# A change to a kernel

A Trainium2 kernel in raw Bass. Each change is traced through the code before it is run; then its result is given, and at the end why.

## The inputs

The reference program's inputs, by name, type and shape:

~~~text
L0_attn_x: float32 [16, 512, 256]
L0_attn_ln1_g: float32 [256]
L0_attn_ln1_b: float32 [256]
L0_attn_ln2_g: float32 [256]
L0_attn_ln2_b: float32 [256]
L0_attn_W_qkv: float32 [256, 768]
L0_attn_W_O: float32 [256, 256]
L0_attn_b_O: float32 [256]
L0_attn_W_ug: float32 [256, 384]
L0_attn_b_ug: float32 [384]
L0_attn_B_w: float32 [256, 128]
L0_attn_A: float32 [128]
L0_attn_C_w: float32 [128, 256]
L0_attn_mlp_W1: float32 [256, 1024]
L0_attn_mlp_b1: float32 [1024]
L0_attn_mlp_W2: float32 [1024, 256]
L0_attn_mlp_b2: float32 [256]
L0_ffn_gate_w: float32 [256, 8]
L0_ffn_dense_1_w: float32 [8, 1024, 256]
L0_ffn_dense_1_b: float32 [8, 1024]
L0_ffn_dense_2_w: float32 [8, 256, 512]
L0_ffn_dense_2_b: float32 [8, 256]
L0_c: float32 [16, 256]
L0_wmod: float32 [256, 1536]
~~~

## The kernel

This version passes the check below. Parts that the changes do not touch are left out, as marked.

~~~python
import math
from contextlib import ExitStack
import concourse.bass as bass
from concourse import mybir
ALU = mybir.AluOpType
ACT = mybir.ActivationFunctionType
AX = mybir.AxisListType
F32 = mybir.dt.float32
F16 = mybir.dt.float16
BF16 = mybir.dt.bfloat16
I32 = mybir.dt.int32
U32 = mybir.dt.uint32
P = 128
D = 256
KD = D // P
L = 512
TT = L // P
WIN = 64
NW = L // WIN
H = 16
DH = D // H
PAIRS = H // 2
# ... lines 23 to 38 left out
        self.sem, self.per = sem, per
    def at(self, i, n):
        return max(i * self.per + n, 0) if isinstance(i, int) else i * self.per + n
# ... lines 42 to 48 left out
    def counter(self, name, per=1):
        return Counter(self.ctx.enter_context(self.nc.semaphore(self.phase + name)), per)
# ... lines 51 to 84 left out
    pe.matmul(out, lhs[0], rhs[1], start=False, stop=False)
    return pe.matmul(out, lhs[1], rhs[0], start=False, stop=stop)
class Startup:
    def __init__(self, nc, ctx, din, w, scratch, out, n_rows, banks):
        self.din, self.w, self.scratch, self.out, self.n_rows, self.pm = din, w, scratch, out, n_rows, banks
        self.NB = din["cT"].shape[2]
        self.jobs = [
            (w["qk"], din["Wqk"], None), (w["v"], din["Wv"], None), (w["drive"], din["Bw"], din["Wu"]),
            (w["g"], din["Wg"], None), (w["o"], din["WO"], None), (w["c"], din["Cw"], None),
            (w["w1"], din["W1"], None), (w["w2"], din["W2"], None), (w["gate"], din["gate_w"], None),
        ]
        self.rows = [(w["bg3"], din["b_g"]), (w["bo3"], din["b_O"]), (w["b23"], din["mlp_b2"])]
        m = Memory(nc, ctx, "setup_")
        self.stage = [m.sb(f"stage{j}", [P, dst[0].shape[1], dst[0].shape[2]]) for j, (dst, _, _) in enumerate(self.jobs)]
        self.added = m.sb("added", [P, KD, S])
        self.wmod = m.sb("wmod", [P, KD, 6 * D])
        self.cT = m.sb("cT", [P, KD, self.NB])
        self.th = m.sb("th", [P, KD, self.NB])
        self.sc = m.sb("sc", [P, KD, self.NB])
        self.mod = m.sb("mod", [self.NB, 6 * D])
        self.sgn = m.sb("sgn", [self.NB, D])
        self.neg = m.sb("neg", [self.NB, D])
        self.maskg = m.sb("maskg", [P, 2, 4])
        self.blank = m.sb("blank", [P, BLANK, 2])
        self.zeros = m.sb("zeros", [P, ROWS // P, 2 * D])
        self.brow = m.sb("brow", [1, 3, D])
        self.parts = m.sb("parts", [1, 3, 3, D], BF16)
        self.c_in = m.counter("c_in")
        self.b_in = m.counter("b_in")
        self.v_in = m.counter("v_in")
        self.c_made = m.counter("c_made")
        self.mod_mm = m.counter("mod_mm")
        self.mod_sb = m.counter("mod_sb")
        self.mod_out = m.counter("mod_out")
# ... lines 119 to 125 stand in the diff
        self.bparts = m.counter("bparts")
        self.bsplit = m.counter("bsplit")
        self.blanked = m.counter("blanked")
        self.blank_out = m.counter("blank_out")
        self.job_in = [m.counter(f"job_in{j}") for j in range(5)]
        self.group = [0, 1, 2, 3, 3, 3, 4, 4, 4]
        self.mod_in = [m.counter(f"mod_in{n}") for n in range(3)]
    def arrived(self, eng, j):
        eng.wait_ge(self.job_in[self.group[j]].sem, (16, 16, 32, 48, 48)[self.group[j]])
    def load_modulation(self, act):
        act.dma_start(self.cT[:], self.din["cT"]).then_inc(self.c_in.sem, 16)
        src = self.din["wmod"].rearrange("(k p) n -> p k n", p=P)
        for n in range(3):
            act.dma_start(self.wmod[:, :, n * 512:(n + 1) * 512], src[:, :, n * 512:(n + 1) * 512]
                          ).then_inc(self.mod_in[n].sem, 16)
    def load_job(self, sp, j):
        _, src, plus = self.jobs[j]
        sp.dma_start(self.stage[j][:], src.rearrange("(k p) n -> p k n", p=P)).then_inc(self.job_in[self.group[j]].sem, 16)
        if plus is not None:
            sp.dma_start(self.added[:], plus.rearrange("(k p) n -> p k n", p=P)).then_inc(self.job_in[self.group[j]].sem, 16)
    def load_vectors(self, sp):
        w, din = self.w, self.din
        for dst, src in ((w["g1"], din["ln1_g"]), (w["b1"], din["ln1_b"]), (w["bu"], din["b_u"]), (w["A"], din["A"]),
                         (w["g2"], din["ln2_g"]), (w["b2"], din["ln2_b"]), (w["mb1"], din["mlp_b1"])):
            sp.dma_start(dst[:], src).then_inc(self.v_in.sem, 16)
        for j, (_, b) in enumerate(self.rows):
            sp.dma_start(self.brow[:, j, :], b.rearrange("(a n) -> a n", a=1)).then_inc(self.b_in.sem, 16)
    def store_shift_and_scale(self, sp):
        sp.wait_ge(self.mod_sb.sem, 2)
        sp.dma_start(self.scratch["mod"][:, 0:2 * D], self.mod[:, 0:2 * D]).then_inc(self.mod_out.sem, 16)
    def store_rest(self, sp):
        sp.wait_ge(self.mod_sb.sem, 13)
        sp.dma_start(self.scratch["mod"][:, 2 * D:], self.mod[:, 2 * D:]).then_inc(self.mod_out.sem, 16)
# ... lines 159 to 163 left out
    def copy_constants(self, sp):
        sp.wait_ge(self.bparts.sem, 1)
        for name in ("twoI", "maskq", "pick"):
            sp.dma_start(self.w[name][WIN:P], self.w[name][0:WIN]).then_inc(self.b_in.sem, 16)
# ... lines 168 to 178 left out
    def high_part(self, act, j):
# ... lines 180 to 184 left out
        act.copy(dst[0][:], self.stage[j][:]).then_inc(self.high.sem, 1)
# ... lines 186 to 189 left out
    def modulation(self, pe):
        pe.wait_ge(self.c_made.sem, 3)
        for n in range(3):
            pe.wait_ge(self.mod_in[n].sem, 16)
            for k in range(KD):
                last = pe.matmul(self.pm[n][0:self.NB, :], self.sc[:, k, :], self.wmod[:, k, n * 512:(n + 1) * 512],
                                 start=(k == 0), stop=(k == KD - 1))
            last.then_inc(self.mod_mm.sem, 1)
    def silu(self, dve):
        dve.wait_ge(self.c_made.sem, 1)
        dve.scalar_tensor_tensor(out=self.sc[:], in0=self.th[:], scalar=1.0, in1=self.cT[:], op0=ALU.add,
                                 op1=ALU.mult).then_inc(self.c_made.sem, 1)
        dve.wait_ge(self.c_made.sem, 2)
        dve.tensor_scalar(self.sc[:], self.sc[:], 0.5, None, ALU.mult).then_inc(self.c_made.sem, 1)
    def copy_modulation(self, dve, n):
        dve.wait_ge(self.mod_mm.sem, n + 1)
        dve.tensor_copy(self.mod[:, n * 512:(n + 1) * 512], self.pm[n][0:self.NB, :]).then_inc(self.mod_sb.sem, 1)
    def raise_scale(self, dve, half, done):
        scale_ = self.mod[:, (3 * half + 1) * D:(3 * half + 2) * D]
        dve.wait_ge(self.mod_sb.sem, done)
        dve.tensor_scalar(scale_, scale_, 1.0, None, ALU.add).then_inc(self.mod_sb.sem, 1)
    def floor_gate(self, dve, half, done):
        gate_ = self.mod[:, (3 * half + 2) * D:(3 * half + 3) * D]
        dve.wait_ge(self.mod_sb.sem, done)
        dve.tensor_scalar(self.sgn[:], gate_, 0.0, 2.0, ALU.is_ge, ALU.mult).then_inc(self.mod_sb.sem, 1)
        dve.tensor_scalar(self.neg[:], gate_, -1.0, None, ALU.mult).then_inc(self.mod_sb.sem, 1)
        dve.wait_ge(self.mod_sb.sem, done + 2)
        dve.scalar_tensor_tensor(out=gate_, in0=self.neg[:], scalar=0.25, in1=gate_, op0=ALU.max,
                                 op1=ALU.max).then_inc(self.mod_sb.sem, 1)
        dve.wait_ge(self.mod_sb.sem, done + 3)
        dve.scalar_tensor_tensor(out=gate_, in0=self.sgn[:], scalar=-1.0, in1=gate_, op0=ALU.add,
                                 op1=ALU.mult).then_inc(self.mod_sb.sem, 1)
    def first_modulation(self, dve):
        self.copy_modulation(dve, 0)
        self.raise_scale(dve, 0, 1)
    def other_modulation(self, dve):
        self.floor_gate(dve, 0, 4)
        self.raise_scale(dve, 1, 8)
        self.floor_gate(dve, 1, 9)
    def add_drive(self, dve):
        src = self.stage[2]
# ... lines 231 to 237 stand in the diff
        for part in range(2):
            dve.tensor_scalar(self.w["nc"][part][:], self.w["c"][part][:], -1.0, None, ALU.mult
                              ).then_inc(self.shaped.sem, 1)
    def split_rows(self, pool):
        pool.wait_ge(self.b_in.sem, 48)
        for q in range(3):
            pool.tensor_copy(self.parts[:, :, q, :], self.brow[:]).then_inc(self.bparts.sem, 1)
            pool.wait_ge(self.bparts.sem, 2 * q + 1)
            if q < 2:
                pool.tensor_tensor(self.brow[:], self.brow[:], self.parts[:, :, q, :], ALU.subtract
                                   ).then_inc(self.bparts.sem, 1)
                pool.wait_ge(self.bparts.sem, 2 * q + 2)
    def constants(self, pool):
        n = 0
        def step(ins):
            nonlocal n
            n += 1
            ins.then_inc(self.filled.sem, 1)
            pool.wait_ge(self.filled.sem, n)
        step(pool.memset(self.w["identf"][:], 1.0))
        step(pool.affine_select(out=self.w["identf"][:], in_=self.w["identf"][:], compare_op=ALU.is_equal, fill=0.0,
                                base=0, pattern=[[-1, P]], channel_multiplier=1))
        for name in ("identb", "identh"):
            step(pool.tensor_copy(self.w[name][:], self.w["identf"][:]))
        pool.sem_inc(self.made.sem, 1)
        step(pool.memset(self.maskg[:], 1.0))
        for par in range(2):
            v = self.maskg[:, par, :]
            step(pool.affine_select(out=v, in_=v, compare_op=ALU.is_ge, fill=0.0, base=-DH * par,
# ... lines 267 to 273 stand in the diff
            step(pool.memset(self.w[name][:], 0.0))
        step(pool.tensor_copy(self.w["twoI"][0:WIN, 0:WIN], self.w["identf"][0:WIN, 0:WIN]))
        step(pool.tensor_copy(self.w["twoI"][0:WIN, WIN:P], self.w["identf"][0:WIN, 0:WIN]))
        for var in range(2):
            v = self.w["maskq"][0:WIN, var, :, :]
            step(pool.affine_select(out=v, in_=v, compare_op=ALU.is_gt, fill=MASKED, base=0,
                                    pattern=[[0, 4], [1, P]], channel_multiplier=-1))
            step(pool.affine_select(out=v, in_=v, compare_op=ALU.is_ge, fill=MASKED, base=WIN,
                                    pattern=[[0, 4], [-1, P]], channel_multiplier=1))
            if var == 1:
                step(pool.affine_select(out=v, in_=v, compare_op=ALU.is_ge, fill=MASKED, base=-WIN,
                                        pattern=[[0, 4], [1, P]], channel_multiplier=0))
        step(pool.memset(self.w["pick"][:], -1.0))
        step(pool.affine_select(out=self.w["pick"][:], in_=self.w["pick"][:], compare_op=ALU.is_equal, fill=0.0,
                                base=0, pattern=[[-1, 4], [0, P]], channel_multiplier=1))
        step(pool.memset(self.w["before"][:], 1.0))
        step(pool.affine_select(out=self.w["before"][:], in_=self.w["before"][:], compare_op=ALU.is_gt, fill=0.0,
                                base=0, pattern=[[1, P]], channel_multiplier=-1))
        step(pool.memset(self.w["ones"][:], 1.0))
        for name in ("xTh", "xTl"):
            step(pool.memset(self.w[name][:, :, 0:WIN], 0.0))
        step(pool.memset(self.w["Kz"][:].bitcast(F32), 0.0))
        step(pool.memset(self.w["mx"][:], 0.0))
        step(pool.memset(self.w["halfone"][:], 0.0))
        for a in range(2):
            step(pool.memset(self.w["halfone"][:, a, DH * a:DH * a + DH], 1.0))
        step(pool.memset(self.w["V"][:], 0.0))
        pool.sem_inc(self.made.sem, 1)
    def blanks(self, pool):
        pool.memset(self.zeros[:], 0.0).then_inc(self.blanked.sem, 1)
        pool.memset(self.blank[:], 0.0).then_inc(self.blanked.sem, 1)
        pool.wait_ge(self.blanked.sem, 2)
        pool.iota(self.blank[:, :, 0:1].bitcast(I32), pattern=[[0, BLANK // ROWS], [1, ROWS]], base=self.n_rows,
                  channel_multiplier=0).then_inc(self.blanked.sem, 1)
def mixer(nc, din, w, keep, scratch, out, NB):
    with ExitStack() as ctx:
        m = Memory(nc, ctx, "mixer_")
        x = m.sb("x", [P, TT, D])
        shsc = m.sb("shsc", [P, 2, D])
        nrm, x1 = keep["nrm"], keep["x1"]
        h = m.sb("h", [P, TT, D])
        hres = m.sb("hres", [P, TT, D])
        stats = m.sb("stats", [P, 2 * TT, 6])
        mv = m.sb("mv", [P, 2 * TT, 2])
        ve = m.sb("ve", [P, 2 * TT])
        rs = m.sb("rs", [P, 2 * TT])
        nt = m.sb("nt", [P, 2 * TT])
        off = m.sb("off", [P, TT])
        xTf = m.sb("xTf", [P, KD, L])
        Qh = m.sb("Qh", [P, 2, NW, 2, WIN], F16)
        Ql = m.sb("Ql", [P, 2, NW, 2, WIN], F16)
        xTh, xTl, V, mx = (w[n] for n in ("xTh", "xTl", "V", "mx"))
        Kt = m.sb("Kt", [P, 2, 2, L], F16)
        Kz = w["Kz"]
        drv = m.sb("drv", [P, L])
        st = m.sb("st", [P, L])
        sth = m.sb("sth", [P, L], F16)
        stl = m.sb("stl", [P, L], F16)
        prob = m.sb("prob", [P, 2, PAIRS * P])
        rden = m.sb("rden", [P, 2, KD, WIN])
        on = m.sb("on", [P, 2, KD, WIN])
        oTh = m.sb("oTh", [P, 2, L], F16)
        oTl = m.sb("oTl", [P, 2, L], F16)
        mix = m.sb("mix", [P, TT, D])
        sc = m.ps("sc", [P, 4, 512])
        pj = m.ps("pj", [P, 2, 512])
        pv = m.ps("pv", [P, 512])
        pm = m.ps("pm", [P, 512])
        maxT = pm[:, 0:P // 2].bitcast(BF16)
# ... lines 343 to 350 stand in the diff
        s_moments = m.counter("s_moments", 16)
        x1_moments = m.counter("x1_moments", 8)
        n1_sb = m.counter("n1_sb", TT)
        n1_out, x1_out, n1_in = keep["n1_out"], keep["x1_out"], keep["n1_in"]
        s_seed = m.counter("s_seed", 2 * SEED)
        s_rstd = m.counter("s_rstd", 2 * NEWTON + SHIFT)
        s_norm0 = m.counter("s_norm0", 4)
        s_h = m.counter("s_h", 2)
        s_norm1 = m.counter("s_norm1", 4)
        h_kept = m.counter("h_kept", 16)
        xT_mm = m.counter("xT_mm", 2)
        xT_f = m.counter("xT_f", 2)
        xT_hi = m.counter("xT_hi", 2)
        xT_lo = m.counter("xT_lo", 2)
        q_mm = m.counter("q_mm", 2)
        q_hi = m.counter("q_hi", 4)
        q_lo = m.counter("q_lo", 4)
        k_mm = m.counter("k_mm", 2)
# ... lines 369 to 376 stand in the diff
        st_hi = m.counter("st_hi", 1)
        st_lo = m.counter("st_lo", 1)
        q_scores = m.counter("q_scores", 2 * NW)
        maxed = m.counter("maxed", NW)
        maxT_mm = m.counter("maxT_mm", NW)
        maxT_sb = m.counter("maxT_sb", NW)
        k_scores = m.counter("k_scores", NW)
        exped = m.counter("exped", NW)
        pv_mm = m.counter("pv_mm", NW)
        recip = m.counter("recip", NW)
        o_norm = m.counter("o_norm", NW)
        oT_hi = m.counter("oT_hi", NW)
        oT_lo = m.counter("oT_lo", NW)
        gate_mm = m.counter("gate_mm", 2)
        out_mm = m.counter("out_mm", TT)
        gate_sb = m.counter("gate_sb", 2)
        gated = m.counter("gated", TT)
        mixed = m.counter("mixed", TT)
        x1_sb = m.counter("x1_sb", TT)
        gate_out = m.counter("gate_out", 16 * TT)
        h_first = m.counter("h_first")
        start = Startup(nc, ctx, din, w, scratch, out, NB * L, [pm[:], pv[:], sc[:, 3, :]])
        block = ctx.enter_context(nc.Block(no_gpsimd_drain=True))
        pvT = [bank[:, 0:2 * KD * WIN].rearrange("p (v g q) -> p v g q", v=2, g=KD) for bank in (pv, pj[:, 1, :])]
        steps = range(NW + 3)
        NORMS = {2: (5, 6), 3: (7,), NW: (8,)}
        def by_window(ap):
            return ap.rearrange("p (n q) -> p n q", n=NW)
        def loop(eng, body):
            body(0, False)
            with eng.Fori(1, NB - 1) as b:
                body(b, False)
            body(NB - 1, True)
        @block.sync
        def _(sp):
            def load(b):
                load_x(b)
                load_modulation(b)
            def load_tile(b, t):
                sp.dma_start(x[:, t, :], din["x"][bass.ds(b, 1), t * P:(t + 1) * P, :].rearrange(
                    "a p d -> (a p) d")).then_inc(x_in.sem, 16)
            def load_x(b):
                for t in range(TT):
                    load_tile(b, t)
# ... lines 421 to 426 stand in the diff
            def body(b, more):
                sp.wait_ge(k_lo.sem, k_lo.at(b, 2))
                for j in range(4):
                    r = slice(32 * j, 32 * j + 32)
                    sp.dma_start(Kz[r, j % 2, :, :, WIN:], Kt[r, :, :, :]).then_inc(k_spread.sem, 16)
                if isinstance(b, int) and b == 0:
                    start.store_bias_rows(sp)
# ... lines 434 to 439 stand in the diff
                    start.store_blanks(sp)
                gate = scratch["mod"][bass.ds(b, 1), 5 * D:6 * D].to_broadcast([P, D])
                for n, (part, t) in enumerate((("gate", 0), ("gate", 1), ("x", 0), ("gate", 2), ("x", 1), ("gate", 3),
                                               ("x", 2), ("x", 3))):
                    if more and n == 0:
# ... lines 445 to 450 stand in the diff
                    elif more:
                        load_tile(b + 2, t)
                    if n > 5 and not (isinstance(b, int) and b == 0):
                        sp.wait_ge(n1_sb.sem, n1_sb.at(b - 1, 2 * n - 10))
                        store_n1(b - 1, 2 * n - 12)
                if more:
                    load_modulation(b + 2)
                sp.wait_ge(x1_sb.sem, x1_sb.at(b, TT))
                sp.dma_start(scratch["x1"][bass.ds(b, 1), :, :].rearrange("a (t p) d -> p (a t) d", p=P),
                             x1[:]).then_inc(x1_out.sem, 16)
            load_x(0)
            start.load_job(sp, 0)
            start.load_vectors(sp)
            for j in range(1, len(start.jobs)):
                start.load_job(sp, j)
            start.store_shift_and_scale(sp)
            sp.wait_ge(start.mod_out.sem, 16)
            load_modulation(0)
            sp.wait_ge(s_norm0.sem, 4)
            sp.wait_ge(s_h.sem, 2)
            load(1)
            start.copy_constants(sp)
            body(0, True)
            with sp.Fori(1, NB - 2) as b:
                body(b, True)
            body(NB - 2, False)
            sp.wait_ge(xT_mm.sem, 2 * NB)
            sp.wait_ge(n1_out.sem, n1_out.at(NB - 2, 0))
            sp.dma_start(nrm[:], scratch["n1"][0, :, :].rearrange("(t p) d -> p t d", p=P)).then_inc(n1_in.sem, 16)
            body(NB - 1, False)
            sp.wait_ge(start.blank_out.sem, 48)
            sp.wait_ge(start.v_in.sem, 16 * 7)
            sp.wait_ge(gate_out.sem, 16 * TT * NB)
        @block.tensor
        def _(pe):
            def transpose_x(b):
                pe.wait_ge(s_norm1.sem, s_norm1.at(b, 4))
                pe.wait_ge(maxed.sem, maxed.at(b, 0))
                for k in range(KD):
                    for t in range(TT):
                        last = pe.transpose(x_bank[k][:, t * P:(t + 1) * P], nrm[:, t, k * P:(k + 1) * P],
                                            w["identf"][:])
                    last.then_inc(xT_mm.sem, 1)
            def columns(out, weight, c, done):
                for k in range(KD):
                    last = hi_lo_products(pe, out, [a[:, k, c:c + P] for a in weight],
                                          [a[:, k, WIN:] for a in (xTh, xTl)], k == 0, k == KD - 1)
# ... lines 498 to 504 stand in the diff
                                              [a[:, k, :] for a in w["v"]], k == 0, k == KD - 1)
                last.then_inc(v_mm.sem, 1)
            def made_once(b, *made):
                if isinstance(b, int) and b == 0:
                    for sig, count in made:
                        pe.wait_ge(sig.sem, count)
            def project_keys(b):
                made_once(b, (start.made, 2), (start.low, 3))
                pe.wait_ge(xT_lo.sem, xT_lo.at(b, 2))
                for c in range(2):
                    columns(k_bank[c], w["qk"], (2 + c) * P, k_mm)
            def project(b):
                pe.wait_ge(gate_sb.sem, gate_sb.at(b, 0))
                for c in range(2):
                    columns(q_bank[c], w["qk"], c * P, q_mm)
                pe.wait_ge(mixed.sem, mixed.at(b, -1))
# ... lines 521 to 529 stand in the diff
                return a[half_rows(h), c, n, :, :].rearrange("p a q -> p (a q)")
            def scores_by_query(b, n):
                var = 1 if n == 0 else 0
                if n == 0:
                    pe.wait_ge(q_lo.sem, q_lo.at(b, 4))
                else:
                    pe.wait_ge(maxed.sem, maxed.at(b, n))
                for h in range(2):
                    r = half_rows(h)
                    pe.matmul(sc[:, h, :], w["twoI"][r, :], w["maskq"][r, var, :, :], start=True, stop=False)
                for c in range(2):
                    for j in range(2):
                        for h in range(2):
                            at = (2 * c + j) * P
                            last = pe.matmul(sc[:, h, at:at + P], queries(Qh, h, c, n),
                                             Kz[half_rows(h), j, 0, c, WIN * n:WIN * n + P], start=False,
                                             stop=(c + j == 2))
                            if c + j == 2:
                                last.then_inc(q_scores.sem, 1)
            def scores_by_key(b, n):
                pe.wait_ge(maxT_sb.sem, maxT_sb.at(b, n + 1))
                if n > 0:
                    pe.wait_ge(exped.sem, exped.at(b, n))
                var = 1 if n == 0 else 0
                for h in range(2):
                    r = half_rows(h)
                    pe.matmul(sc[:, 2 + h, :], w["maskq"][r, var, 0, :],
                              w["twoI"][r, :].unsqueeze(1).to_broadcast([WIN, 4, P]), start=True, stop=False)
                for c in range(2):
                    for j in range(2):
                        at = (2 * c + j) * P
                        keys = slice(WIN * n, WIN * n + P)
                        for h in range(2):
                            r = half_rows(h)
                            pe.matmul(sc[:, 2 + h, at:at + P], w["pick"][r, 2 * c + j, :], w["shift"][r, n % 2, :],
                                      start=False, stop=False)
                        for i, q in ((0, Qh), (0, Ql), (1, Qh)):
                            for h in range(2):
                                last = pe.matmul(sc[:, 2 + h, at:at + P], Kz[half_rows(h), j, i, c, keys],
                                                 queries(q, h, c, n), start=False, stop=(c + j == 2 and i == 1))
# ... lines 570 to 575 stand in the diff
                    pe.wait_ge(o_norm.sem, o_norm.at(b, n - 1))
                for g in range(KD):
                    for a in range(2):
                        for j in range(4):
                            at = (j // 2 * 4 + g * 2 + j % 2) * P + WIN * a
                            r = slice(2 * DH * j, 2 * DH * j + 2 * DH)
                            pe.matmul(pvT[n % 2][r, 0, g, :], V[:, n, 4 * g + j, a, :], prob[:, n % 2, at:at + WIN],
                                      start=(a == 0), stop=(a == 1))
                heads = prob[:, n % 2, :].rearrange("p (h g j a q) -> p h j a g q", h=2, g=KD, j=2, a=2)
                for a in range(2):
                    for j in range(4):
                        r = slice(2 * DH * j, 2 * DH * j + 2 * DH)
                        last = pe.matmul(pvT[n % 2][r, 1, :, :], w["halfone"][:, a, :], heads[:, j // 2, j % 2, a, :, :],
# ... lines 589 to 595 stand in the diff
                        hi_lo_products(pe, out, [a[:, k, tok:tok + P] for a in (xTh, xTl)],
                                       [a[:, k, :] for a in w["g"]], k == 0, False)
                    last = pe.matmul(out, w["ones"][:], w["bg3"][:], start=False, stop=True)
                last.then_inc(gate_mm.sem, 1)
            def outputs(b, t):
                pe.wait_ge(oT_lo.sem, oT_lo.at(b, 2 * t + 2))
                if t == 0:
                    pe.wait_ge(st_lo.sem, st_lo.at(b, 1))
                    pe.wait_ge(maxT_sb.sem, maxT_sb.at(b, NW))
                elif t == 1:
                    pe.wait_ge(exped.sem, exped.at(b, NW))
                elif t == 3:
                    pe.wait_ge(o_norm.sem, o_norm.at(b, NW))
                tok = slice(t * P, (t + 1) * P)
                att, y = out_bank[t][:, 0:D], out_bank[t][:, D:]
                hi_lo_products(pe, y, [sth[:, tok], stl[:, tok]], [a[:, 0, :] for a in w["c"]], True, True)
                for par in range(2):
                    hi_lo_products(pe, att, [a[:, par, tok] for a in (oTh, oTl)],
                                   [a[:, par, :] for a in w["o"]], par == 0, False)
                hi_lo_products(pe, att, [sth[:, tok], stl[:, tok]], [a[:, 0, :] for a in w["nc"]], False, False)
                pe.matmul(att, w["ones"][:], w["bo3"][:], start=False, stop=True).then_inc(out_mm.sem, 1)
            def body(b, last):
                project(b)
                for s in steps:
                    if s == 0:
                        made_once(b, (start.b_in, 96))
                        pe.wait_ge(k_spread.sem, k_spread.at(b, 64))
                    if s < NW:
# ... lines 624 to 634 stand in the diff
                        gates(b, 1)
                    if 0 <= s - 2 < NW:
                        values(b, s - 2)
                    if s == NW:
                        made_once(b, (start.shaped, 3))
                        outputs(b, 0)
                    if s == NW and not last:
                        transpose_x(b + 1)
                    if s < NW:
                        pe.wait_ge(maxed.sem, maxed.at(b, s + 1))
                        pe.transpose(maxT, mx[:, s % 2, :], w["identb"][:]).then_inc(maxT_mm.sem, 1)
                    if s == 0:
                        made_once(b, (start.low, 6), (start.bsplit, 16 * 9))
                        gates(b, 0)
                    if s == NW + 1:
                        outputs(b, 1)
                    if s == NW + 2:
                        outputs(b, 2)
                outputs(b, 3)
                if not last:
                    project_keys(b + 1)
            start.modulation(pe)
            pe.wait_ge(start.made.sem, 1)
            transpose_x(0)
            project_keys(0)
            loop(pe, body)
        @block.scalar
        def _(act):
            def affine(b):
                for k in range(KD):
                    act.wait_ge(xT_mm.sem, xT_mm.at(b, k + 1))
                    if k == 0:
                        act.wait_ge(xT_lo.sem, xT_lo.at(b, 0))
                    act.activation(xTf[:, k, :], x_bank[k], ACT.Identity, bias=w["b1"][:, k:k + 1],
                                   scale=w["g1"][:, k:k + 1]).then_inc(xT_f.sem, 1)
                for k in range(KD):
                    act.wait_ge(xT_f.sem, xT_f.at(b, k + 1))
                    act.copy(xTh[:, k, WIN:], xTf[:, k, :]).then_inc(xT_hi.sem, 1)
            def normalize_x1(b, tiles):
                done = (NB, NEWTON) if isinstance(b, int) and b == NB - 2 else (b + 2, 2 * NEWTON)
                act.wait_ge(s_rstd.sem, s_rstd.at(done[0], done[1] + SHIFT))
                act.wait_ge(x1_out.sem, x1_out.at(b + 1, 0))
                for t in tiles:
                    act.activation(x1[:, t, :], x1[:, t, :], ACT.Identity, bias=off[:, t:t + 1],
                                   scale=rs[:, TT + t:TT + t + 1]).then_inc(n1_sb.sem, 1)
            def high_keys(b):
                for c in range(2):
                    act.wait_ge(k_mm.sem, k_mm.at(b, c + 1))
                    act.copy(Kt[:, 0, c, :], k_bank[c]).then_inc(k_hi.sem, 1)
            def open_gates(b, u):
                act.wait_ge(gate_mm.sem, gate_mm.at(b, u + 1))
                if u == 0:
                    act.wait_ge(x1_sb.sem, x1_sb.at(b, 0))
                act.activation(mix[:, 2 * u:2 * u + 2, :].rearrange("p t d -> p (t d)"), gate_bank[u],
                               ACT.Tanh, scale=0.5).then_inc(gate_sb.sem, 1)
            def body(b, last):
                for c in range(2):
                    act.wait_ge(q_mm.sem, q_mm.at(b, c + 1))
                    for par in range(2):
                        act.mul(Qh[:, c, :, par, :], by_window(q_bank[c]), w["parity"][:, par:par + 1]
                                ).then_inc(q_hi.sem, 1)
                act.wait_ge(drive_mm.sem, drive_mm.at(b, 1))
# ... lines 697 to 706 stand in the diff
                        n = s - 1
                        act.wait_ge(k_scores.sem, k_scores.at(b, n + 1))
                        act.activation(prob[:, n % 2, :].rearrange("p (c j) -> p c j", c=2), sc[:, 2:4, :],
                                       ACT.Exp, scale=SCALE).then_inc(exped.sem, 1)
                    if s == 1:
                        act.wait_ge(scanned.sem, scanned.at(b, 1))
                        act.copy(sth[:], st[:]).then_inc(st_hi.sem, 1)
                    if s < 2:
                        open_gates(b, s)
                    if 0 <= s - 3 < NW:
                        n = s - 3
                        act.wait_ge(o_norm.sem, o_norm.at(b, n + 1))
                        act.copy(oTh[:, :, WIN * n:WIN * n + WIN], on[:, n % 2, :, :]).then_inc(oT_hi.sem, 1)
                    if s in (6, 7) and not (isinstance(b, int) and b == 0):
                        normalize_x1(b - 1, (2 * s - 12, 2 * s - 11))
                    if s == NW + 1 and not last:
                        affine(b + 1)
                if not last:
                    high_keys(b + 1)
            start.load_modulation(act)
            start.tanh(act)
            for j in range(6):
                start.high_part(act, j)
            act.wait_ge(start.v_in.sem, 16 * 7)
            affine(0)
            for j in range(6, 9):
                start.high_part(act, j)
            act.wait_ge(start.shaped.sem, 1)
            high_keys(0)
            loop(act, body)
        def moments(dve, b, src, tiles):
            for t in tiles:
                dve.bn_stats(stats[:, t, :], src[:, t, :]).then_inc(s_moments.sem, 1)
# ... lines 740 to 784 left out
        def _(dve):
            def split_x(b):
                for k in range(KD):
                    dve.wait_ge(xT_hi.sem, xT_hi.at(b, k + 1))
                    dve.tensor_tensor(xTl[:, k, WIN:], xTf[:, k, :], xTh[:, k, WIN:], ALU.subtract
# ... lines 790 to 805 left out
            def body(b, last):
# ... lines 807 to 810 left out
                for c in range(2):
                    dve.wait_ge(q_hi.sem, q_hi.at(b, 2 * c + 2))
                    for par in range(2):
                        dve.scalar_tensor_tensor(out=Ql[:, c, :, par, :], in0=by_window(q_bank[c]),
                                                 scalar=w["parity"][:, par:par + 1], in1=Qh[:, c, :, par, :],
                                                 op0=ALU.mult, op1=ALU.subtract).then_inc(q_lo.sem, 1)
                if not last:
                    layer_norms(dve, b + 1, 2)
                for s in steps:
# ... lines 820 to 823 left out
                    if s < NW:
                        dve.wait_ge(q_scores.sem, q_scores.at(b, 2 * s + 2))
                        dve.tensor_reduce(mx[:, s % 2, :].rearrange("p (h r) -> p h r", h=2)[:, :, 0:4],
                                          sc[:, 0:2, :].rearrange("p h (j k) -> p h j k", j=4),
# ... lines 828 to 830 left out
                    if 0 <= s - 3 < NW:
# ... lines 832 to 847 left out
                    elif s == 3:
                        aggregate(dve, NB, 1)
                    if s < NW:
# ... lines 851 to 857 left out
                    if s == NW + 2 and not last:
                        split_x(b + 1)
                    if s > NW:
                        mix_tokens(b, s - NW - 1)
# ... lines 862 to 865 left out
            def refine(half):
# ... lines 867 to 875 left out
                dve.sem_inc(s_rstd.sem, NEWTON + (SHIFT if half else 0) - 10)
# ... lines 877 to 911 left out
        def _(pool):
            def inverse_deviation(b, half):
# ... lines 914 to 922 left out
                elif half == 1:
                    pool.sem_inc(s_rstd.sem, SHIFT)
# ... lines 925 to 932 left out
            def body(b, last):
# ... lines 934 to 942 left out
                for n in range(NW):
                    tok = slice(WIN * n, WIN * n + WIN)
# ... lines 945 to 957 left out
            pool.sem_inc(s_h.sem, 2)
# ... lines 959 to 963 left out
def mlp(nc, din, w, x_w, scratch, out, NB, keep, capacity):
    assert NB <= 2 * E
    with ExitStack() as ctx:
# ... lines 967 to 999 left out
        pj = m.ps("pj", [P, 2, 512])
# ... lines 1001 to 1080 left out
        def _(pe):
            def transpose_x(b):
                for k in range(KD):
# ... lines 1084 to 1086 left out
                    for t in range(TT):
                        last = pe.transpose(pj[:, k, t * P:(t + 1) * P], nrm[:, t, k * P:(k + 1) * P],
                                            w["identf"][:])
                    last.then_inc(xT_mm.sem, 1)
            def hidden(b, c):
# ... lines 1092 to 1095 left out
                for k in range(KD):
                    last = hi_lo_products(pe, pj[:, c % 2, :], [a[:, k, c * P:(c + 1) * P] for a in w["w1"]],
# ... lines 1098 to 1159 left out
        def _(act):
            def copy_rows(a):
                for u in range(2):
                    act.wait_ge(hT_mm.sem, hT_mm.at(a, u + 1))
                    act.copy(hT[:, 2 * u:2 * u + 2, :, :].rearrange("p t i q -> p (t i q)"), pt[:, u, :]
                             ).then_inc(hT_sb.sem, 1)
            def x_parts(b):
                for k in range(KD):
                    act.wait_ge(xT_mm.sem, xT_mm.at(b, k + 1))
                    act.activation(xTf[:, k, :], pj[:, k, :], ACT.Identity, bias=w["b2"][:, k:k + 1],
                                   scale=w["g2"][:, k:k + 1]).then_inc(xT_f.sem, 1)
                for k in range(KD):
                    act.wait_ge(xT_f.sem, xT_f.at(b, k + 1))
                    act.copy(xT[0][:, k, :], xTf[:, k, :]).then_inc(xT_hi.sem, 1)
# ... lines 1174 to 1183 left out
            def body(b, behind, last):
                if behind >= 3:
                    weigh(b - 3)
                for c in range(FMC + 1):
# ... lines 1188 to 1191 left out
                    if c < FMC:
                        act.wait_ge(hid_mm.sem, hid_mm.at(b, c + 1))
                        low_done(act, b, c - HB)
                        act.activation(hid[:, c % HB, :], pj[:, c % 2, :], ACT.Gelu, bias=w["mb1"][:, c:c + 1]
                                       ).then_inc(hid_f.sem, 1)
                    if c > 0:
                        act.wait_ge(hid_f.sem, hid_f.at(b, c))
                        act.copy(hd[0][:, c - 1, :], hid[:, (c - 1) % HB, :]).then_inc(hid_hi.sem, 1)
# ... lines 1200 to 1204 left out
                for _, area, places in piece(b):
                    act.copy(places[0], area).then_inc(piece_hi.sem, 1)
# ... lines 1207 to 1395 left out
def plan(nc, keep, capacity, n_tiles):
    with ExitStack() as ctx:
# ... lines 1398 to 1401 left out
        tile, ex, before, first = (row(n, n_tiles) for n in ("tile", "ex", "before", "first"))
# ... lines 1403 to 1405 left out
        made = m.counter("made")
# ... lines 1407 to 1409 left out
        def _(pool):
            pool.iota(start[:], pattern=[[capacity, E]], base=0, channel_multiplier=0,
                      allow_small_or_imprecise_dtypes=True).then_inc(made.sem, 1)
            pool.iota(tile[:], pattern=[[1, n_tiles]], base=0, channel_multiplier=0,
                      allow_small_or_imprecise_dtypes=True).then_inc(made.sem, 1)
            pool.memset(ones[:], 1.0).then_inc(made.sem, 1)
        @block.vector
        def _(dve):
# ... lines 1418 to 1420 left out
            dve.wait_ge(made.sem, 3)
# ... lines 1422 to 1453 left out
def expert_weights(nc, din, x, first):
    with ExitStack() as inner:
# ... lines 1456 to 1473 left out
        def _(act):
            for n, (_, area, places) in enumerate(jobs):
                act.wait_ge(loaded.sem, 16 * (n + 1))
                act.copy(places[0], area).then_inc(split_hi.sem, 1)
# ... lines 1478 to 1484 left out
def experts(nc, w, x, keep, scratch, out, capacity, n_tiles):
# ... lines 1486 to 1491 left out
    with ExitStack() as ctx:
# ... lines 1493 to 1504 left out
        pv = m.ps("pv", [P, 2, 512])
        py = m.ps("py", [P, 2, 512])
# ... lines 1507 to 1511 left out
        g_sb, v_sb, v_cut = m.counter("g_sb", 4), m.counter("v_sb", 4), m.counter("v_cut", 2)
# ... lines 1513 to 1551 left out
        def _(pe):
# ... lines 1553 to 1561 left out
            def up(tile, u, e):
                pe.wait_ge(xT_sb.sem, xT_sb.at(tile, 1))
                for q in range(2):
                    pe.wait_ge(g_sb.sem, g_sb.at(tile - 1, 2 * q + 2))
                    pe.wait_ge(v_sb.sem, v_sb.at(tile - 1, 2 * q + 2))
                    for part, bank in ((0, pg), (1, pv)):
# ... lines 1568 to 1600 left out
        def _(act):
            def copy_rows(tile, u):
                act.wait_ge(turned.sem, turned.at(tile, 1))
                act.copy(xT[:, u, :, :, :].rearrange("p i k r -> p (i k) r"), pt[:]).then_inc(xT_sb.sem, 1)
            def body(tile, i, s):
                u = s % 2
                e = expert_of(act, tile)
                def gates_and_values(q):
                    act.wait_ge(h_f.sem, h_f.at(tile - 1, q + 1))
                    act.wait_ge(up_mm.sem, up_mm.at(tile, q + 1))
                    for dst, bank, bias, fn, done in ((g, pg, 0, ACT.Gelu_apprx_sigmoid, g_sb),
                                                      (v, pv, FC, ACT.Identity, v_sb)):
# ... lines 1613 to 1615 left out
                def high(q):
                    act.wait_ge(down_mm.sem, down_mm.at(tile - 1, 0))
                    act.wait_ge(h_f.sem, h_f.at(tile, q + 1))
                    act.copy(flat(h[0], u, q), hf[:, q, :]).then_inc(h_hi.sem, 1)
# ... lines 1620 to 1629 left out
        def _(dve):
            def body(tile, i, s):
                u = s % 2
                def cut(q):
                    dve.wait_ge(v_sb.sem, v_sb.at(tile, 2 * q + 2))
# ... lines 1635 to 1703 left out
def program(nc, din, out, scratch, NB):
    capacity = NB * L + ROWS
    with ExitStack() as ctx:
# ... lines 1707 to 1716 left out
        with ExitStack() as dense:
# ... lines 1718 to 1729 left out
            with ExitStack() as mixer_only:
# ... lines 1731 to 1746 left out
                for name in ("xTh", "xTl"):
                    const(name, [P, KD, WIN + L], F16)
                const("Kz", [P, 2, 2, 2, WIN + L], F16)
                const("V", [P, NW, PAIRS, 2, 2 * DH])
# ... lines 1751 to 1804 left out
~~~

## The check

Each version is built for the chip and then run in the instruction-level simulator with its race detector on. The run must end, and the outputs must be finite and agree with the reference within bounds. A version can fail by a data race, a semaphore race, a deadlock, NaN or inf, wrong values, a read of memory that it has not written, or a refusal by the build. The simulator fills memory that was never written with NaN and refuses most reads of bytes that still belong to an earlier tile.

## Change 1, to the kernel above

~~~diff
--- before.py
+++ after.py
@@ -119,7 +119,6 @@
         self.summed = m.counter("summed")
         self.high = m.counter("high")
         self.low = m.counter("low")
-        self.grouped = m.counter("grouped")
         self.shaped = m.counter("shaped")
         self.filled = m.counter("filled")
         self.made = m.counter("made")
@@ -231,7 +230,7 @@
         self.arrived(dve, 2)
         dve.tensor_tensor(src[:], src[:], self.added[:], ALU.add).then_inc(self.summed.sem, 1)
     def parity(self, dve):
-        dve.wait_ge(self.grouped.sem, 1)
+        dve.wait_ge(self.made.sem, 2)
         dve.tensor_reduce(self.w["parity"][:], self.maskg[:], AX.X, ALU.add).then_inc(self.shaped.sem, 1)
     def negate(self, dve):
         dve.wait_ge(self.low.sem, 6)
@@ -267,7 +266,6 @@
                                     pattern=[[-2 * DH, 4]], channel_multiplier=1))
             step(pool.affine_select(out=v, in_=v, compare_op=ALU.is_ge, fill=0.0, base=DH * par + DH - 1,
                                     pattern=[[2 * DH, 4]], channel_multiplier=-1))
-        pool.sem_inc(self.grouped.sem, 1)
         for name in ("bg3", "bo3", "b23"):
             step(pool.memset(self.w[name][:], 0.0))
         for name in ("twoI", "maskq", "shift"):
@@ -343,8 +341,8 @@
         x_bank = k_bank = [sc[:, 0, :], sc[:, 1, :]]
         q_bank = [pj[:, 0, :], pj[:, 1, :]]
         drive_bank = sc[:, 2, :]
-        v_bank = [sc[:, 3, :], pj[:, 0, :], pj[:, 1, :], pv[:]]
-        gate_bank = [pj[:, 0, :], pj[:, 1, :]]
+        v_bank = [sc[:, 3, :], pj[:, 0, :]]
+        gate_bank = [pj[:, 1, :], pj[:, 0, :]]
         out_bank = [pm[:], sc[:, 2, :], sc[:, 3, :], pv[:]]
         x_in = m.counter("x_in", 16 * TT + 16)
         dve_passed, pool_passed = m.counter("dve_passed"), m.counter("pool_passed")
@@ -369,8 +367,9 @@
         k_hi = m.counter("k_hi", 2)
         k_lo = m.counter("k_lo", 2)
         k_spread = m.counter("k_spread", 64)
-        v_mm = m.counter("v_mm", 4)
+        v_mm = m.counter("v_mm", 2)
         v_sb = m.counter("v_sb", 4)
+        v_moved = m.counter("v_moved", 16 * (NW - 1))
         drive_mm = m.counter("drive_mm", 1)
         drive_sb = m.counter("drive_sb", 1)
         scanned = m.counter("scanned", 1)
@@ -421,6 +420,10 @@
             def store_n1(b, t):
                 sp.dma_start(scratch["n1"][bass.ds(b, 1), t * P:(t + 2) * P, :].rearrange("a (t p) d -> p (a t) d", p=P),
                              x1[:, t:t + 2, :]).then_inc(n1_out.sem, 16)
+            def move_values(n):
+                if n > 0:
+                    sp.dma_start(V[0:WIN, n], V[WIN:P, n - 1]).then_inc(v_moved.sem, 16)
+                sp.dma_start(V[WIN:P, n], V[0:WIN, n + 1]).then_inc(v_moved.sem, 16)
             def load_modulation(b):
                 row = scratch["mod"][bass.ds(b, 1), 0:2 * D].rearrange("a (i d) -> a i d", i=2)
                 sp.dma_start(shsc[:], row.to_broadcast([P, 2, D])).then_inc(x_in.sem, 16)
@@ -434,6 +437,9 @@
                 sp.wait_ge(x1_sb.sem, x1_sb.at(b, 0))
                 sp.wait_ge(s_h.sem, s_h.at(b, 2))
                 sp.dma_start(hres[:], h[:]).then_inc(h_kept.sem, 16)
+                sp.wait_ge(v_sb.sem, v_sb.at(b, 4))
+                for n in (0, 2):
+                    move_values(n)
                 if isinstance(b, int) and b == 0:
                     start.store_rest(sp)
                     sp.wait_ge(start.mod_out.sem, 32)
@@ -445,6 +451,8 @@
                         sp.wait_ge(s_h.sem, s_h.at(b, 4))
                     else:
                         sp.wait_ge(maxed.sem, maxed.at(b, n + 1))
+                    if n in (1, 2):
+                        move_values(2 * n + 2)
                     if part == "gate":
                         sp.dma_start(scratch["xs"][bass.ds(b * L + t * P, P), D:2 * D], gate
                                      ).then_inc(gate_out.sem, 16)
@@ -498,7 +506,7 @@
                 last.then_inc(done.sem, 1)
             def value_rows(u):
                 for i in range(2):
-                    t0 = WIN * (2 * u + i)
+                    t0 = WIN + P * (2 * u + i)
                     for k in range(KD):
                         last = hi_lo_products(pe, v_bank[u][:, i * D:(i + 1) * D],
                                               [a[:, k, t0:t0 + P] for a in (xTh, xTl)],
@@ -521,9 +529,8 @@
                 columns(drive_bank, w["drive"], 0, drive_mm)
                 made_once(b, (start.mod_sb, 4))
                 value_rows(0)
-                for u in (1, 2):
-                    pe.wait_ge(q_lo.sem, q_lo.at(b, 2 * u))
-                    value_rows(u)
+                pe.wait_ge(q_lo.sem, q_lo.at(b, 2))
+                value_rows(1)
             def half_rows(h):
                 return slice(WIN * h, WIN * h + WIN)
             def queries(a, h, c, n):
@@ -570,6 +577,10 @@
                 last.then_inc(k_scores.sem, 1)
             def values(b, n):
                 pe.wait_ge(exped.sem, exped.at(b, n + 1))
+                if n == 0:
+                    pe.wait_ge(v_moved.sem, v_moved.at(b, 16 * 3))
+                elif n == 4:
+                    pe.wait_ge(v_moved.sem, v_moved.at(b, 16 * 7))
                 if n == 1:
                     pe.wait_ge(gate_sb.sem, gate_sb.at(b, 2))
                 elif n > 1:
@@ -589,7 +600,8 @@
                                          start=(a == 0), stop=(a == 1))
                 last.then_inc(pv_mm.sem, 1)
             def gates(b, u):
-                pe.wait_ge(v_sb.sem, v_sb.at(b, 2 * u + 2))
+                if u == 1:
+                    pe.wait_ge(v_sb.sem, v_sb.at(b, 4))
                 for i in range(2):
                     out, tok = gate_bank[u][:, i * D:(i + 1) * D], WIN + (2 * u + i) * P
                     for k in range(KD):
@@ -624,11 +636,10 @@
                         scores_by_query(b, s)
                     if s == 0:
                         pe.wait_ge(mixed.sem, mixed.at(b, 0))
-                        value_rows(3)
                     if s == 1:
                         pe.wait_ge(drive_sb.sem, drive_sb.at(b, 1))
                     if s == 1:
-                        pe.wait_ge(v_sb.sem, v_sb.at(b, 1))
+                        pe.wait_ge(v_sb.sem, v_sb.at(b, 2))
                     if 0 <= s - 1 < NW:
                         scores_by_key(b, s - 1)
                     if s == 1:
@@ -697,10 +708,9 @@
                 act.wait_ge(scanned.sem, scanned.at(b, 0))
                 act.activation(drv[:], drive_bank, ACT.Identity, bias=w["bu"][:, 0:1]).then_inc(drive_sb.sem, 1)
                 for u in range(4):
-                    act.wait_ge(v_mm.sem, v_mm.at(b, u + 1))
-                    blocks = V[:, 2 * u:2 * u + 2].rearrange("p n i a (c d) -> p (n i) (a c) d", c=2)
-                    act.copy(blocks[:, :, 0:4:3, :],
-                             v_bank[u].rearrange("p (m a d) -> p m a d", m=2 * PAIRS, a=2)
+                    act.wait_ge(v_mm.sem, v_mm.at(b, u // 2 + 1))
+                    act.copy(V[:, 2 * u + 1].rearrange("p i a (c d) -> p i (a c) d", c=2)[:, :, 0:4:3, :],
+                             v_bank[u // 2][:, u % 2 * D:(u % 2 + 1) * D].rearrange("p (m a d) -> p m a d", m=PAIRS, a=2)
                              ).then_inc(v_sb.sem, 1)
                 for s in steps:
                     if 0 <= s - 1 < NW:
~~~

### Trace

1. The hunks in order:
   - Counter `grouped` goes. `parity` now waits `made >= 2`, and the `sem_inc` of `grouped` goes.
   - `v_bank` shrinks to `sc[:, 3]` and `pj[:, 0]`. `gate_bank` becomes `pj 1`, `pj 0`.
   - `v_mm` goes from 4 to 2 per batch. `v_moved` is new, at 16 * 7 = 112 per batch.
   - `move_values(n)` is added: SP DMAs from V to V.
   - SP body gains a wait on `v_sb`, moves for n = 0 and 2, and moves for 4 and 6 inside the eight-trip loop.
   - `value_rows` reads at a 128-token stride. `project` makes two calls.
   - `values` waits `v_moved` at 48 (n = 0) and 112 (n = 4).
   - `gates` waits `v_sb` only for u = 1. `value_rows(3)` goes, and the s = 1 wait rises to `v_sb` 2.
   - ACT copies half banks into `V[:, 2u+1]`.

2. Does `parity` still see a finished `maskg`? Pool increments `made` at the end of `constants`, and every `step` waits on `filled`, so `made >= 2` implies that `maskg` is complete. Could the later wait block a cycle? The printed `constants` waits only on `filled`. PE `project_keys(0)` already needs `made` 2, and ACT's wait on `shaped` 1 stands before `high_keys(0)`, which needs those keys. No cycle shows. The DVE call site is left out.

3. Value indices. PE call (u, i) starts at 64 + 128(2u + i): 64, 192, 320, 448, which are windows 1, 3, 5, 7. The last ends at 576 = WIN + L, in bounds. ACT trip u = 0 reads bank 0 columns 0:256 into `V[:, 1]`, u = 1 reads bank 0 columns 256:512 into `V[:, 3]`, and u = 3 reads bank 1's second half into `V[:, 7]`. Its waits are `u // 2 + 1` = 1, 1, 2, 2, matching the two increments of `v_mm`. With PAIRS = 8, a = 2, d = 16 the half is 256 columns, and the selected `0:4:3` blocks hold 8 * 2 * 16 = 256.

4. Even windows. Window n covers padded tokens 64n to 64n + 127. `V[0:WIN, n] <- V[WIN:P, n - 1]` gives tokens 64n to 64n + 63, and `V[WIN:P, n] <- V[0:WIN, n + 1]` gives the rest. For n = 0 the lower half is padding, kept at zero by `memset(self.w["V"][:], 0.0)`. The zero blocks of odd windows are moved with the rows. For n = 6 the source is window 7, which exists. The trips give 1 + 2 + 2 + 2 = 7 DMAs, or 112, equal to the counter's period. Both sides are SBUF and the partition dim is dim 0. The values are right if everything has landed.

5. Overwrites of V across batches. Can ACT overwrite odd windows of batch b while a move reads them? ACT's next write needs `v_mm` of b + 1, issued by PE after `values(b, 4)` waited for 112 (b + 1), the full total issued so far. Can a move of batch b overwrite an even window that PE of batch b - 1 reads? SP waits `v_sb.at(b, 4)`, which follows `v_mm` of b, and the Trainium skill's TensorE page states that matmuls complete in program order. Both sides are held.

6. PSUM banks. `gates(b, 0)` writes `pj 1`, formerly `q_bank[1]`. `scores_by_query(b, 0)` waited `q_lo` 4, and no values occupy that bank now. `value_rows(1)` writes `pj 0` after `q_lo` 2, the two increments of c = 0. `gates(b, 1)` writes `pj 0` after `v_sb` 4, when ACT has read it. `scores_by_key(b, 0)` writes `sc 3` after `v_sb` 2, both halves of bank 0. `values(b, 1)` writes `pj 1` after `gate_sb` 2. `pv` at `values(b, 0)` follows `mixed.at(b, 0)`, waited at s = 0. Each reader is done before its bank is rewritten.

7. Could SP's earlier wait hang? `v_sb.at(b, 4)` needs the PE projections, ACT's drive copy and `q_lo`. For b = 0, PE needs `mod_sb` 4, which precedes `store_rest`'s 13. `project` waits on nothing that SP issues after this point. No cycle in the printed lines.

8. What does `v_moved >= 48` prove at `values(b, 0)`? For b = 0 it is meant to cover three DMAs: one for n = 0 and two for n = 2. Can `move_values(4)` be issued before PE passes that wait? It is issued in SP trip 1, after `maxed.at(b, n + 1)` = `maxed` 2. No SP wait between the first three DMAs and this one is on `v_moved`. From the second batch on the waits are on `s_h` or `maxed`, and that batch's moves feed none of them.

9. PE order around that point. s = 1 runs `scores_by_query(b, 1)`, then `wait_ge(maxed.sem, maxed.at(b, s + 1))`, that is `maxed` 2. Only at s = 2 does `values(b, 0)` wait for 48. So `maxed` 2, which releases DMAs 4 and 5, must come before PE reaches the wait for 48. Trip 2 needs `maxed` 3, which follows `scores_by_query(b, 2)`, also before `values(b, 0)` within s = 2, so DMAs 6 and 7 may be out as well.

10. Does the shared SP queue order the completions? The Trainium skill's DMA page says completion is not FIFO per issuing engine, and that a cumulative threshold on a semaphore shared by DMAs in flight can pass before the earlier one has fully landed, through the later one's increments. Here, from the second batch on, up to seven DMAs of 16 add to `v_moved` with nothing ordering the first three before the others. There a batch's count of 48 can be formed with DMA 1 unfinished and DMA 4 finished. For a middle batch the base is 112b, and the same sum holds at 112b + 48. The last batch takes the same path through `maxed`.

11. Do other counters show this pattern? `job_in` is split by group and waited at each group's total. `mod_out` is waited at 16 on SP before the second store is issued. `b_in` 48 is waited by Pool before `bparts` lets `copy_constants` start. `k_spread` is waited at its full 64. Each of these closes the earlier set before more increments are issued, and `v_moved` at 48 does not. The wait at 112 is sound, being the full total.

12. Weighing. Layout, bank reuse and totals close. The fault is the partial threshold of 48: increments of moves 4 and 5, possibly 6 and 7, can meet it. The resulting V reads would also be unordered with DMAs 1 to 3, but the ambiguous wait is the root and should be reported first. In practice the timing would likely give right values, so the race detector is what should object. The forecast is a semaphore race on `v_moved`.

Verdict before the run: it fails with a semaphore race (chance of passing: 14 in 100).

### Result

The version failed with a semaphore race.

~~~text
SemaphoreRace: PE (I-1392) waits for semaphore $128 mixer_v_moved >= 160, which can be met by SP (I-165) (incremented it to 128), SP (I-166) (incremented it to 144), SP (I-167) (incremented it to 160) and also by SP (I-167) (incremented it to 160), SP (I-191) (incremented it to 176), SP (I-192) (incremented it to 192): on hardware the wait may pass after either.
~~~

## Trying a fix

Steps 8 to 10 found this fault. The message shows batch 1: 160 is 112 + 48, I-165 to I-167 are the three counted moves, and I-191 and I-192 fit `move_values(4)`. SP must see `v_moved.at(b, 16 * 3)` before issuing those; this needs no second counter.

~~~diff
--- before.py
+++ after.py
@@ -452,4 +452,6 @@
                     else:
                         sp.wait_ge(maxed.sem, maxed.at(b, n + 1))
+                    if n == 1:
+                        sp.wait_ge(v_moved.sem, v_moved.at(b, 16 * 3))
                     if n in (1, 2):
                         move_values(2 * n + 2)
~~~

The last four moves are now issued after the first three have landed, so their increments are ordered after those that 48 counts. The wait at 112 is still the full total. SP waits only for DMAs that it has already issued, so no cycle arises, and no semaphore is added. The remaining risk is a second fault in the new bank or V ordering that the first message hid; the printed waits appear to cover it. Chance of passing: 90 in 100.

The patched version passed the check.

The run confirms that the added wait removes the race and exposes no second fault in the simulator; the patched version was not run on a chip. It cures the fault, and the whole change stays. It gives up an overlap: at trip `n == 1` SP's queue, later loads and stores included, now waits until the first three moves have landed. A separate counter for moves 4 and 6, waited at `16 * 4` in `values(b, 4)`, should keep that overlap; no run tried it.

## Why change 1 failed

The deciding rule is in the Trainium skill's DMA page: a DMA's 16 is a sum of separate engine completions, so a later DMA can fill a shared count. An increment outside the count is safe once it is ordered after the wait or after the counted increments; the added SP wait gives the second order. Before the change, once the `memset` of `V` was done, only ACT copies wrote `V`, counted by `v_sb`. On a chip the same page reports stale partitions from such sharing, so PE could multiply with rows not yet moved.

The trace in hindsight. The forecast was right, and steps 8 to 10 decided it. Step 8 leaves out the first batch: there `store_rest` waits for `mod_sb` 13, which DVE reaches only at `s == 3`, after PE has passed its wait for 48, so in that batch moves 4 and 6 are ordered after PE's wait, and the message shows batch 1. Its account of SP's waits between the moves also passes over left-out lines, and step 12's "would likely give right values" is a guess that no run shows. Since the patched version passed the same check, the layout, bank reuse and deadlock doubts of steps 2 to 7 are settled for the simulator only.

To carry over. When a wait counts only part of what several DMAs add to one semaphore, check that every increment it does not count is ordered after the wait or after the increments that it counts, whichever queue issues the DMA.
